# A change to a kernel

A Trainium2 kernel in Tile for eight cores. Each change is traced through the code before it is run; then its result is given, and at the end why.

## The inputs

From the reference program:

~~~python
kernel_name = 'mk_recurrent_d1_jaxref_r4_0cc78c'
_drawn_inputs = setup_float32
def setup_float32(seed: int=0):
    np.random.seed(seed)
    _w = jnp.asarray
    def _L0_attn_setup():
        import jax, jax.numpy as jnp
        import numpy as np
        B, S, D = (2, 512, 1024)
        NH, NKV = (32, 8)
        HD = D // NH
        NREP = NH // NKV
        SCALE = HD ** (-0.5)
        key = jax.random.key(0)
        kx, kq, kk, kv, ko = jax.random.split(key, 5)
        s = 0.02
        return {'x': jax.random.normal(kx, (B, S, D), dtype=jnp.float32), 'wq': jax.random.normal(kq, (D, NH * HD), dtype=jnp.float32) * s, 'wk': jax.random.normal(kk, (D, NKV * HD), dtype=jnp.float32) * s, 'wv': jax.random.normal(kv, (D, NKV * HD), dtype=jnp.float32) * s, 'wo': jax.random.normal(ko, (NH * HD, D), dtype=jnp.float32) * s}
    _L0_attn_in = _L0_attn_setup()
    def _L0_ffn_setup():
        import jax, jax.numpy as jnp
        import numpy as np
        B, S, D, O, E, R = (2, 1024, 1024, 1024, 8, 16)
        TOP_K = 2
        SCALING = 32.0 / 16.0
        key = jax.random.key(0)
        k = jax.random.split(key, 6)
        x = jax.random.normal(k[0], (B, S, D), dtype=jnp.float32)
        W_base = jax.random.normal(k[1], (O, D), dtype=jnp.float32) * 0.02
        b_base = jax.random.normal(k[2], (O,), dtype=jnp.float32) * 0.02
        W_router = jax.random.normal(k[3], (E, D), dtype=jnp.float32) * 0.01
        lora_A = jax.random.normal(k[4], (E, R, D), dtype=jnp.float32) * (1.0 / np.sqrt(D))
        lora_B = jax.random.normal(k[5], (E, O, R), dtype=jnp.float32) * 0.02
        return {'x': x, 'W_base': W_base, 'b_base': b_base, 'W_router': W_router, 'lora_A': lora_A, 'lora_B': lora_B}
    _L0_ffn_in = _L0_ffn_setup()
    _d = {'L0_attn_x': _L0_attn_in['x'], 'L0_attn_wq': _L0_attn_in['wq'], 'L0_attn_wk': _L0_attn_in['wk'], 'L0_attn_wv': _L0_attn_in['wv'], 'L0_attn_wo': _L0_attn_in['wo'], 'L0_ffn_W_base': _L0_ffn_in['W_base'], 'L0_ffn_b_base': _L0_ffn_in['b_base'], 'L0_ffn_W_router': _L0_ffn_in['W_router'], 'L0_ffn_lora_A': _L0_ffn_in['lora_A'], 'L0_ffn_lora_B': _L0_ffn_in['lora_B']}
    _x0 = _d['L0_attn_x']
    _d['L0_attn_x'] = jax.random.normal(jax.random.fold_in(jax.random.key(0), 1), (2, 2048, 1024), dtype=_x0.dtype)
    del _x0
    return _d
def setup_float32(seed=0):
    import zlib
    import numpy as np
    out = dict(_drawn_inputs(seed))
    spreads = {}
    factors = {'L0_attn_wq': 8.0,
     'L0_attn_wk': 8.0,
     'L0_attn_wv': 3.862,
     'L0_attn_wo': 3.914,
     'L0_ffn_W_base': 4.694,
     'L0_ffn_b_base': 25.433,
     'L0_ffn_W_router': 8.0,
     'L0_ffn_lora_A': 8.0,
     'L0_ffn_lora_B': 8.0}
    for name, (base, spread) in spreads.items():
        noise = np.random.default_rng([zlib.crc32(name.encode()), seed]).standard_normal(out[name].shape)
        drawn = base * np.exp(spread * noise) if base else spread * noise
        out[name] = jnp.asarray(drawn.astype(out[name].dtype))
    for name, factor in factors.items():
        out[name] = (out[name] * factor).astype(out[name].dtype)
    return out
def setup_inputs():
    return {k: jnp.asarray(v).astype(jnp.bfloat16) for k, v in setup_float32(0).items()}
~~~

## The kernel

This version passes the check below. Parts that the changes do not touch are left out, as marked.

~~~python
import concourse.bass as bass
import concourse.tile as tile
from concourse import mybir
BF = mybir.dt.bfloat16
F32 = mybir.dt.float32
U32 = mybir.dt.uint32
AF = mybir.ActivationFunctionType
ALU = mybir.AluOpType
AX = mybir.AxisListType
ALL = ("core_a", "core_b", "hbm")
GROUP = [list(range(8))]
SCALE = 32.0 ** -0.5
SHIFT = 70.0 / SCALE
NEG = -1.0e30
WARM = 2
LOW = 1.0e-30
LASTPM = 1.001
def input_shard_spec():
    return {
        "L0_attn_wq": (None, ALL),
        "L0_attn_wk": (None, ALL),
        "L0_attn_wv": (None, ALL),
        "L0_ffn_W_base": (ALL, None),
        "L0_ffn_b_base": (ALL,),
        "L0_ffn_lora_B": (None, ALL, None),
    }
def kernel(tc, ins, outs):
# ... lines 28 to 31 left out
    row0 = pid * 128 + (pid // 4) * 1536
    from contextlib import ExitStack
    with ExitStack() as es:
        pool = lambda name, bufs: es.enter_context(tc.sbuf_pool(name=name, bufs=bufs))
        cst = pool("cst", 1)
        big = pool("big", 3)
        wk2 = pool("wk2", 2)
# ... lines 39 to 44 left out
        def T(p, shape, dt, name, tag=None):
            return p.tile(shape, dt, name=name, tag=tag or name)
        E = mybir.EngineType
# ... lines 48 to 50 left out
        def load_x(p):
            if p < 3:
                nc.sync.dma_start(out=xo[p][:], in_=x[bass.ds(row0 + p * 512, 128), :])
            else:
                for b in range(2):
                    nc.sync.dma_start(out=xo[p][64 * b:64 * b + 64, :], in_=x[bass.ds(pid * 64 + 2048 * b + 1536, 64), :])
        def halves_x():
            for b in range(2):
                for n in range(2):
                    nc.sync.dma_start(out=xo[3][64 * n:64 * n + 64, 512 * b:512 * b + 512], in_=x[bass.ds(pid * 64 + 2048 * b + 1536, 64), 512 * n:512 * n + 512])
# ... lines 61 to 71 left out
        def gate_load(t):
            nc.gpsimd.memset(t, 0.0)
        def base_loads():
            gate_load(wb_in[:, 0:1])
            nc.sync.dma_start(out=wb_in[:], in_=ins["L0_ffn_W_base"][:, :])
            nc.sync.dma_start(out=lb_in[:], in_=ins["L0_ffn_lora_B"][:, :, :].rearrange("e o r -> o e r"))
            nc.sync.dma_start(out=bcol[:], in_=ins["L0_ffn_b_base"][:].rearrange("(o a) -> o a", a=1))
        def lora_loads():
            gate_load(xo[2][:, 0:1])
            load_x(2)
            nc.sync.dma_start(out=la_in[:], in_=ins["L0_ffn_lora_A"][:, :, :].flatten_outer_dims())
            nc.sync.dma_start(out=wr_in[:], in_=ins["L0_ffn_W_router"][:, :])
            load_x(3)
        wo = T(cst, [128, 8, 1024], BF, "wo")
        def const(shape, dt, name, fill, *sels, eng=None):
            t = T(cst, shape, dt, name)
            (eng or nc.gpsimd).memset(t[:], fill)
            for pattern, cmp, v, base, cm, rows in sels:
                nc.gpsimd.affine_select(out=t[rows, :], in_=t[rows, :], pattern=pattern, compare_op=cmp, fill=v, base=base, channel_multiplier=cm)
            return t
        def zeros(shape, name, eng):
            t = T(cst, shape, BF, name)
            fl = t[:]
            if len(shape) == 3:
                fl = fl.rearrange("p a b -> p (a b)")
            eng.memset(fl.bitcast(U32), 0)
            return t
# ... lines 99 to 103 left out
        KT = [zeros([128, 4, 128], f"KT{b}", nc.vector) for b in range(2)]
        mbt = [zeros([128, 4, 128], f"mbt{b}", nc.vector) for b in range(2)]
        KA = [T(cst, [128, 2048], BF, f"KA{b}") for b in range(2)]
        for b in range(2):
            nc.gpsimd.memset(KA[b][:].bitcast(U32), 0x3F803F80)
        QA = [[None, None], [None, None]]
        V = [T(cst, [128, 16, 34], BF, f"V{b}") for b in range(2)]
        xT = [T(cst, [128, 9, 128], BF, f"xT{p}") for p in range(4)]
        RS = [T(cst, [128, 2], F32, f"RS{p}") for p in range(4)]
        VAL, VE, STT = {}, {}, {}
        def own_t(p, ks):
            if ks[0] == 0:
                PTR[p] = T(ps_s, [128, 8, 128], BF, "ptr", tag="pS")
            pt = PTR[p]
            for k in ks:
                nc.tensor.transpose(pt[:, k, :], xo[p][:, 128 * k:128 * k + 128], ident[:])
            nc.scalar.copy(xT[p][:, ks[0]:ks[-1] + 1, :], pt[:, ks[0]:ks[-1] + 1, :])
        PTR = {}
        def stat_half(p, h):
            if h == 0:
                STT[p] = T(sm, [128, 2, 6], F32, "st")
            nc.vector.bn_stats(STT[p][:, h, :], xo[p][:, 512 * h:512 * h + 512])
        def stat_pow(p):
            mv = T(sm, [128, 2], F32, "mv")
            nc.vector.bn_aggr(mv[:], STT[p][:])
            vals = T(cst, [128, 3], F32, f"vals{p}")
            ve = T(cst, [128, 1], F32, f"ve{p}")
            nc.vector.tensor_scalar(ve[:], mv[:, 1:2], 1e-5, None, op0=ALU.add)
            nc.gpsimd.tensor_tensor(vals[:, 1:2], ve[:], mhalf[:], op=ALU.pow)
            nc.vector.tensor_copy(vals[:, 0:1], mv[:, 0:1])
            nc.vector.tensor_copy(S9[p][:, 6:7], vals[:, 0:1])
            VAL[p], VE[p] = vals, ve
        def s9_step(p, n):
            vals, s9 = VAL[p], S9[p]
            if n == 0:
                nc.vector.tensor_tensor(vals[:, 2:3], VE[p][:], vals[:, 1:2], op=ALU.mult)
            elif n == 1:
                nc.vector.tensor_copy(s9[:, 0:3], vals[:])
            else:
                nc.vector.tensor_tensor(s9[:, 3:6], vals[:], s9[:, 0:3], op=ALU.subtract)
        def stat_rows(p, early=False):
            pt = T(ps_s, [128, 128], BF, "ptr1", tag="pS") if early else T(ps_m, [128, 128], BF, "ptr1", tag="m")
            nc.tensor.transpose(pt[:], S9[p][:], ident[:])
            return pt
        def stat_copy(p, pt):
            nc.vector.tensor_copy(xT[p][:, 8, :], pt[:])
        def stat_rs(p):
            nc.vector.tensor_copy(RS[p][:, 0:1], VAL[p][:, 1:2])
            nc.vector.tensor_scalar(RS[p][:, 1:2], VAL[p][:, 1:2], 0.5, None, op0=ALU.mult)
        def gather(*pairs, before=None, between=None, middle=None):
            with tc.collective(replica_groups=GROUP, shared_outs=[d[:] for d, _ in pairs], sems=len(pairs)) as cc:
                sems = cc.sems
                if before is not None:
                    before()
                incs = []
                for n, (dst, src) in enumerate(pairs):
                    incs.append(cc.remote_dma_broadcast_einops(dst[:].rearrange("p r k t -> p r (k t)"), src[:].rearrange("p k t -> p (k t)"), remote_sem=sems[n], repeat="R p f -> S p R f"))
                    if n == 0 and between is not None:
                        between()
                if middle is not None:
                    middle[0]()
                for n, (dst, src) in enumerate(pairs):
                    cc.wait_inc(sems[n], incs[n], acquire=[dst[:]])
                    if n == 0 and middle is not None:
                        middle[1]()
        xall = [T(big, [128, 8, 9, 128], BF, f"xa{p}", tag="big") for p in range(3)]
        C = {}
        w9 = T(cst, [128, 192], BF, "w9")
        wbT = T(cst, [128, 10, 128], BF, "wbT")
        def sum_columns(srcT, n, name):
            o9 = T(cst, [n, 128], BF, name)
            nc.vector.memset(o9[:].bitcast(U32), 0)
            pcs = T(ps_m, [n, 1], F32, "pcs", tag="m")
            for k in range(8):
                nc.tensor.matmul(pcs[:], srcT(k), onesq[:, 0:1], start=(k == 0), stop=(k == 7))
            cs = T(sm, [n, 1], F32, name + "s")
            nc.vector.tensor_scalar(cs[:], pcs[:], -1.0, None, op0=ALU.mult)
            nc.vector.tensor_copy(o9[:, 0:1], cs[:])
            nc.vector.tensor_copy(o9[:, 3:4], cs[:])
            nc.vector.tensor_tensor(o9[:, 6:7], cs[:], o9[:, 0:1], op=ALU.subtract)
            return o9
        def weight_sums():
            pc = T(ps_m, [128, 192], F32, "pc", tag="m")
            for k in range(8):
                nc.tensor.matmul(pc[:, 128:192], onesq[:], wkv[:, k, :], start=(k == 0), stop=(k == 7))
            for k in range(8):
                nc.tensor.matmul(pc[:, 0:128], onesq[:], wq[:, k, :], start=(k == 0), stop=(k == 7))
            return pc
        def weight_rows(pc):
            chi = T(cst, [128, 192], BF, "chi")
            nc.vector.tensor_copy(chi[:], pc[:])
            clo = T(cst, [128, 192], F32, "clo")
            nc.vector.tensor_tensor(clo[:], pc[:], chi[:], op=ALU.subtract)
            nc.vector.tensor_scalar(clo[:], clo[:], C["cB"][:], None, op0=ALU.mult)
            nc.vector.scalar_tensor_tensor(w9[:], chi[:], C["cA"][:], clo[:], op0=ALU.mult, op1=ALU.add)
        wball = T(cst, [128, 8, 10, 128], BF, "wball")
        laT = T(cst, [128, 9, 136], BF, "laT")
        PASS, LAT = 0.263, 0.22
        clk = {"pe": 0.0, "act": 0.0, "dve": 0.0}
        slots = [0.0, 0.0]
        INF = 1.0e9
        owner = [None]
        deferred = []
        def pe(us):
            clk["pe"] += us
        def dve(us, after=None):
            t = max(clk["dve"], clk["pe"] + LAT if after is None else after) + us
            clk["dve"] = t
            return t
        def act(us, after=None):
            t = max(clk["act"], clk["pe"] + LAT if after is None else after) + us
            clk["act"] = t
            return t
        def copy(out_, in_, act_us, dve_us, after=None):
            base = clk["pe"] + LAT if after is None else after
            if max(clk["act"], base) + act_us < max(clk["dve"], base) + dve_us:
                nc.scalar.copy(out_, in_)
                return act(act_us, after)
            nc.vector.tensor_copy(out_, in_)
            return dve(dve_us, after)
        def take():
            i = min((0, 1), key=lambda j: slots[j])
            slots[i] = INF
            return i
        def free(t, i):
            slots[i] = t + LAT
        def close():
            owner[0] = None
        QS, RB, KVS, QT, MT, KVT = {}, {}, {}, {}, {}, {}
        LATE = []
        def tok(p, b, k):
            return xall[p][:, :, k, 64 * b:64 * b + 64] if p == 3 else xall[p][:, 4 * b:4 * b + 4, k, :]
        def project_kv(p, pre=None):
# ... lines 237 to 274 left out
            def spread_kt(b):
                kr = slice(64 * b, 64 * b + 32)
                for g in range(4):
                    nc.vector.tensor_copy(KT[b][32 * g:32 * g + 32, g, :], kvs[kr, 0:128])
                dve(0.4)
            def spread(b):
                kr = slice(64 * b, 64 * b + 32)
                nc.vector.tensor_copy(KA[b][0:32, c], kvs[kr, :])
                nc.vector.tensor_copy(KA[b][64:96, c], kvs[kr, :])
                dve(0.4)
# ... lines 285 to 294 left out
            else:
                LATE.extend([lambda: spread(0), lambda: spread_kt(1), lambda: spread(1)])
            KVS[p], KVT[p] = kvs, t
        def project_v(p):
            yield 1, "small", KVT[p]
            sl = take()
            kvs = KVS[p]
            pv = T(ps_m, [128, 4, 4, 32], BF, "pvt", tag="m")
            for j in range(4):
                nc.tensor.transpose(pv[:, j, :, :].rearrange("t a d -> t (a d)"), kvs[:, 128 * j:128 * j + 128], ident[:])
            for bb in range(2):
                nc.vector.tensor_copy(V[bb][:, 4 * p:4 * p + 4, 0:32], pv[:, :, 2 * bb + 1, :])
            free(dve(0.3), sl)
        def project_q(p, b, pre=None):
            c = slice(512 * p, 512 * p + 512)
            if pre is None:
                yield 3, "acc", 0
                sl = take()
                pq = T(ps_m, [128, 512], F32, "pq", tag="m")
            else:
                yield 5, None, 0
                sl, pq = None if b else 1, pre
            for k in range(4 if pre is not None else 0, 9):
                nc.tensor.matmul(pq[:], wq[:, k, :] if k < 8 else w9[:, 0:128], tok(p, b, k), start=(k == 0), stop=(k == 8))
                if k % 3 == 2 and k < 8 and pre is None:
                    yield 3, None, 0
            close()
            qs = T(wk2, [128, 512], BF, f"qs{b}")
            nc.vector.tensor_tensor(qs[:], pq[:], RB[b, p][:], op=ALU.mult)
            t = dve(0.6)
            if sl is not None:
                free(t, sl)
            for h in range(4):
                if p == 0 and b == 1:
                    nc.gpsimd.tensor_copy(QA[b][h // 2][64 * (h % 2):64 * (h % 2) + 32, c], qs[32 * h:32 * h + 32, :])
                elif p < 3:
                    nc.scalar.copy(QA[b][h // 2][64 * (h % 2):64 * (h % 2) + 32, c], qs[32 * h:32 * h + 32, :])
                    act(0.52, t + LAT)
                else:
                    nc.vector.tensor_copy(QA[b][h // 2][64 * (h % 2):64 * (h % 2) + 32, c], qs[32 * h:32 * h + 32, :])
                    dve(0.2)
            QS[b, p], QT[b, p] = qs, t + LAT
        def standin(p, b):
            qs = QS[b, p]
            c = slice(512 * p, 512 * p + 512)
            mx = T(sm, [128, 4, 4], F32, "mx")
            first = p == 0 and b == 0
            if first:
                sa = T(ps_s, [128, 1024], F32, "psxa", tag="pS")
            groups = [(0,), (1,), (2, 3)] if p == 0 else [(0, 1), (2, 3)]
            todo = []
            for grp in groups:
                small = not first or grp[0] == 2
                yield 1, "small" if small else None, QT[b, p]
                sl = take() if small else None
                diag = p == 0 and grp[0] == 0
                nk = 128 if diag else 64
                n = len(grp) * 4 * nk
                if not small:
                    ps = sa[:, 512 * grp[0]:512 * grp[0] + n]
                else:
                    ps = T(ps_m, [128, n], F32, "psx", tag="m")[:]
                ps = ps.rearrange("p (a h k) -> p a h k", h=4, k=nk)
                for j, i in enumerate(grp):
                    nc.tensor.matmul(ps[:, j], qs[:, 128 * i:128 * i + 128], KT[b][:, :, 0:nk], start=True, stop=True)
                def reduce(grp=grp, ps=ps, diag=diag, sl=sl):
                    if diag:
                        tmp = T(ft, [128, 4, 128], F32, "tmpm", tag="f")
                        nc.vector.tensor_tensor(tmp[:], ps[:, 0], cmask[:].rearrange("p (o q) -> p o q", o=1).to_broadcast([128, 4, 128]), op=ALU.add)
                        nc.vector.tensor_reduce(mx[:, 0, :], tmp[:], axis=AX.X, op=ALU.max)
                        dve(0.6)
                    else:
                        nc.vector.tensor_reduce(mx[:, grp[0]:grp[0] + len(grp), :], ps, axis=AX.X, op=ALU.max)
                    t = dve(0.6)
                    if sl is not None:
                        free(t, sl)
                if first:
                    todo.append(reduce)
                else:
                    reduce()
            for fn in todo:
                fn()
            yield from shift_rows(p, b, mx, SHIFT)
        def shift_rows(p, b, mx, shift):
            c = slice(512 * p, 512 * p + 512)
# ... lines 380 to 396 left out
            free(t, sl)
            MT[p, b] = t + LAT
        def exact_rows(p, b):
            mx = T(sm, [128, 4, 4], F32, "mx")
            for i in range(4):
                for h in range(4):
# ... lines 403 to 416 left out
                    nc.vector.tensor_reduce(mx[:, i, h:h + 1], part[:, 0:p + 1 + (i > 0)], axis=AX.X, op=ALU.max)
            yield from shift_rows(p, b, mx, 0.0)
        attT = {}
        acc = {}
        PT = {}
        def units_of(p, b):
            us = []
            for kb in range(4 * p):
                for pr in range(2):
                    us.append([(kb, pr, 0, 0)])
            d = 4 * p
            us += [[(d, pr, 0, 0)] for pr in range(2)]
            us += [[(d + 3, pr, 384, 0), (d + 1, pr, 128, 128)] for pr in range(2)]
            us += [[(d + 2, 0, 256, 0), (d + 2, 1, 256, 256)]]
            return us
        def scores(p, b, unit):
            pS = T(ps_s, [128, 2, 512], F32, "pS")
            P = T(ptp, [128, 2, 512], BF, "P")
# ... lines 435 to 452 left out
            def clamp():
                n = len(diag)
                st = diag[1] - diag[0] if n == 2 else 128
                v = P[:].rearrange("p g (c q) -> p g c q", q=st)[:, :, 0:n, 0:128]
                nc.vector.tensor_tensor(v, v, dmask[:].rearrange("p (a c q) -> p a c q", a=1, c=1).to_broadcast([128, 2, n, 128]), op=ALU.min)
# ... lines 458 to 477 left out
        AT = {}
        def normalise(p, b, parts):
            if (p, b) not in AT:
                AT[p, b] = (T(wk2, [128, 4, 4, 32], BF, "at"), T(sm, [128, 4, 4, 1], F32, "rl"))
            at, rl = AT[p, b]
            for i in parts:
                sl = slice(2 * i, 2 * i + 2)
                nc.vector.reciprocal(rl[:, sl], acc[i][:, :, :, 32:33])
                nc.vector.tensor_tensor(at[:, sl], acc[i][:, :, :, 0:32], rl[:, sl].to_broadcast([128, 2, 4, 32]), op=ALU.mult)
# ... lines 487 to 495 left out
            def running_min():
                nc.vector.tensor_tensor(flag[:], flag[:], rl[:].rearrange("p a b c -> p (a b c)"), op=ALU.min)
# ... lines 498 to 515 left out
        G = [T(cst, [128, 1024], BF, f"G{p}") for p in range(4)]
# ... lines 517 to 529 left out
            t = dve(0.6)
            fi = T(sm, [128, 2], F32, "fi")
            nc.vector.tensor_copy(fi[:], i8[:, 0:2])
            e1 = T(sm, [128, 8], F32, "e1")
            nc.vector.tensor_scalar(e1[:], iota8[:], fi[:, 0:1], None, op0=ALU.is_equal)
            e2 = T(sm, [128, 8], F32, "e2")
            nc.vector.tensor_scalar(e2[:], iota8[:], fi[:, 1:2], None, op0=ALU.is_equal)
            dve(0.3)
            th = T(sm, [128, 1], F32, "th")
            nc.scalar.activation(th[:], d[:], AF.Tanh, scale=0.5)
            yield 0, None, act(0.25, t) + LAT
            w1 = T(sm, [128, 2], F32, "w1")
            nc.vector.tensor_scalar(w1[:, 0:1], th[:], 1.0, None, op0=ALU.add)
            nc.vector.tensor_scalar(w1[:, 1:2], th[:], -1.0, 1.0, op0=ALU.mult, op1=ALU.add)
            nc.vector.tensor_scalar(e1[:], e1[:], w1[:, 0:1], None, op0=ALU.mult)
            wt = T(sm, [128, 8], F32, "wt")
            nc.vector.scalar_tensor_tensor(wt[:], e2[:], w1[:, 1:2], e1[:], op0=ALU.mult, op1=ALU.add)
            hw = T(sm, [128, 8, 16], BF, "hw")
            nc.vector.tensor_tensor(hw[:], pr_[:, 0:128].rearrange("p (e r) -> p e r", e=8), wt[:].rearrange("p (e o) -> p e o", o=1).to_broadcast([128, 8, 16]), op=ALU.mult)
            t = dve(0.5)
            free(t, sl)
            yield 0.3, "small", t + LAT
            sl = take()
            hT = T(sm, [128, 128], BF, "hT")
            pth = T(ps_m, [128, 128], BF, "pth", tag="m")
            nc.tensor.transpose(pth[:], hw[:].rearrange("p e r -> p (e r)"), ident[:])
            nc.vector.tensor_copy(hT[:], pth[:])
            th_ = dve(0.15) + LAT
            free(th_, sl)
            if p == 3:
                for b in range(2):
                    for n in range(2):
                        nc.vector.tensor_copy(RSB[b][64 * n:64 * n + 64, :], RS[3][64 * b:64 * b + 64, :])
                halves_x()
                dve(0.3)
            for n in range(2):
                yield 3, "acc", 0
                sl = take()
                pf = T(ps_m, [128, 512], F32, "pf", tag="m")
                def add(w, k, **flags):
                    if p == 3:
                        for m in range(2):
                            nc.tensor.matmul(pf[64 * m:64 * m + 64, :], w[:, 64 * n:64 * n + 64], wball[:, 4 * m:4 * m + 4, k, :], **flags)
                    else:
                        nc.tensor.matmul(pf[:], w, wball[:, 4 * n:4 * n + 4, k, :], **flags)
                for k in range(8):
                    add(xT[p][:, k, :], k, start=(k == 0), stop=False)
                    if k == 2:
                        yield 3, None, 0
                    if k == 5:
                        yield 4, None, th_
                add(xT[p][:, 8, :], 9, start=False, stop=False)
                add(hT[:], 8, start=False, stop=True)
                close()
                tt = T(ft, [128, 512], F32, "tt", tag="f")
                nc.scalar.activation(tt[:], pf[:], AF.Tanh, scale=(RSB[n] if p == 3 else RS[p])[:, 1:2])
                yield 0, None, act(0.49) + LAT
                nc.vector.scalar_tensor_tensor(G[p][:, 512 * n:512 * n + 512], tt[:], 1.0, pf[:], op0=ALU.add, op1=ALU.mult)
                free(dve(0.6), sl)
            gated.add(p)
        gated, wo_loaded, lora_done = set(), [], []
        RSB = [T(cst, [128, 2], F32, f"RSB{b}") for b in range(2)]
        AR = {}
        def exchange(p):
            ar = T(wk2, [128, 8, 128], BF, "ar")
            AR[p] = ar
            with tc.collective(replica_groups=GROUP, shared_outs=[ar[:]], sems=1) as cc:
                (s,) = cc.sems
                inc = cc.remote_dma_broadcast_einops(ar[:], attT[p][:].rearrange("p b (j t) -> p (b j) t", t=128), remote_sem=s, rearrange="R p S f -> S p R f")
                cc.wait_inc(s, inc, acquire=[ar[:]])
        def exchange_half(b):
            ar = T(wk2, [128, 8, 66], BF, "arh", tag="ar")
            AR[3, b] = ar
            with tc.collective(replica_groups=GROUP, shared_outs=[ar[:]], sems=1) as cc:
                (s,) = cc.sems
                inc = cc.remote_dma_broadcast_einops(ar[:], attT[3][:, b], remote_sem=s, rearrange="R p S f -> S p R f")
                cc.wait_inc(s, inc, acquire=[ar[:]])
        def finish_half(b):
            ar = AR[3, b]
            yo = T(wk2, [128, 512], BF, "yoh", tag="yo")
            yield 3, "acc", XT[3, b]
            sl = take()
            pp = T(ps_m, [128, 512], F32, "pp", tag="m")
            for k in range(8):
                for n in range(2):
                    nc.tensor.matmul(pp[64 * n:64 * n + 64, :], ar[:, k, 0:64], wo[:, k, 512 * n:512 * n + 512], start=(k == 0), stop=(k == 7))
                if k % 3 == 2:
                    yield (3 if k == 2 else 2), None, 0
            close()
            parts = 2 if b == 1 else 1
            w = 512 // parts
            oa = [T(big, [128, 8, w], BF, f"oah{b}", tag="big") for _ in range(parts)]
            with tc.collective(replica_groups=GROUP, shared_outs=[o[:] for o in oa], sems=parts) as cc:
                incs = []
                for m in range(parts):
                    c = slice(512 * b + w * m, 512 * b + w * m + w)
                    v = slice(w * m, w * m + w)
                    y = T(ft, [128, w], F32, "y", tag="f")
                    nc.vector.scalar_tensor_tensor(y[:], pp[:, v], RSB[b][:, 0:1], G[3][:, c], op0=ALU.mult, op1=ALU.mult)
                    free(dve(0.6 / parts), sl)
                    nc.vector.tensor_tensor(yo[:, v], y[:], xo[3][:, c], op=ALU.add)
                    dve(0.6 / parts)
                    incs.append(cc.remote_dma_broadcast_einops(oa[m][:], yo[:, v], remote_sem=cc.sems[m], repeat="R p f -> S p R f"))
                for m in range(parts):
                    cc.wait_inc(cc.sems[m], incs[m], acquire=[oa[m][:]])
            for m in range(parts):
                for n in range(2):
                    nc.sync.dma_start(out=out[b, 1536:2048, 512 * n + w * m:512 * n + w * m + w].rearrange("(r t) o -> t r o", t=64), in_=oa[m][64 * n:64 * n + 64, :, :])
        def finish(p):
            ar = AR[p]
            yo = T(wk2, [128, 1024], BF, "yo")
            for n in range(2):
                cols = slice(512 * n, 512 * n + 512)
                yield 3, "acc", XT[p]
                sl = take()
                pp = T(ps_m, [128, 512], F32, "pp", tag="m")
                for k in range(8):
                    nc.tensor.matmul(pp[:], ar[:, k, :], wo[:, k, cols], start=(k == 0), stop=(k == 7))
                    if k % 3 == 2:
                        yield (3 if k == 2 else 2), None, 0
                close()
                y = T(ft, [128, 512], F32, "y", tag="f")
                nc.vector.scalar_tensor_tensor(y[:], pp[:], RS[p][:, 0:1], G[p][:, cols], op0=ALU.mult, op1=ALU.mult)
                free(dve(0.6), sl)
                nc.vector.tensor_tensor(yo[:, cols], y[:], xo[p][:, cols], op=ALU.add)
                dve(0.6)
            oa = T(big, [128, 8, 1024], BF, f"oa{p}", tag="big")
            with tc.collective(replica_groups=GROUP, shared_outs=[oa[:]], sems=1) as cc:
                (s,) = cc.sems
                inc = cc.remote_dma_broadcast_einops(oa[:], yo[:], remote_sem=s, repeat="R p f -> S p R f")
                cc.wait_inc(s, inc, acquire=[oa[:]])
            for b in range(2):
                nc.sync.dma_start(out=out[b, 512 * p:512 * p + 512, :].rearrange("(j t) o -> t j o", t=128), in_=oa[:, 4 * b:4 * b + 4, :])
        def load_wo():
            yield 0, None, 0
            nc.vector.tensor_copy(wo[:, 0, 0:1], QS[0, 1][:, 0:1])
            dve(0.07)
            nc.sync.dma_start(out=wo[:], in_=ins["L0_attn_wo"][:, :].rearrange("(k p) c -> p k c", p=128))
            wo_loaded.append(1)
        def lora_weights():
            yield 2, "small", 13.5
            sl = take()
            pt = T(ps_m, [128, 8, 128], BF, "ptr", tag="m")
            for k in range(8):
                nc.tensor.transpose(pt[:, k, :], la_in[:, 128 * k:128 * k + 128], ident[:])
            nc.vector.tensor_copy(laT[:, 0:8, 0:128], pt[:])
            free(dve(0.6), sl)
            yield 1, "small", 0
            sl = take()
            pt = T(ps_m, [128, 8, 8], BF, "ptr8", tag="m")
            for k in range(8):
                nc.tensor.transpose(pt[:, k, :], wr_in[:, 128 * k:128 * k + 128], ident[0:8, 0:8])
            nc.vector.tensor_copy(laT[:, 0:8, 128:136], pt[:])
            free(dve(0.1), sl)
            yield 1, "small", clk["dve"] + LAT
            sl = take()
            la9 = sum_columns(lambda k: laT[:, k, 0:128], 128, "la9")
            free(dve(0.2), sl)
            dve(0.6)
            yield 1, "small", 0
            sl = take()
            wr9 = sum_columns(lambda k: laT[:, k, 128:136], 8, "wr9")
            free(dve(0.2), sl)
            t = dve(0.6)
            yield 1, "small", t + LAT
            sl = take()
            pt = T(ps_m, [128, 136], BF, "ptr3", tag="m")
            nc.tensor.transpose(pt[:, 0:128], la9[:], ident[:])
            nc.tensor.transpose(pt[:, 128:136], wr9[:], ident[0:8, 0:8])
            nc.vector.tensor_copy(laT[:, 8, :], pt[:])
            free(dve(0.15), sl)
            lora_done.append(1)
        def run(*gens):
            for g in gens:
                for _ in g:
                    pass
        def base_weights():
            yield 2, None, 7.0
            pt = T(ps_s, [128, 8, 128], BF, "ptr", tag="pS")
            for k in range(8):
                nc.tensor.transpose(pt[:, k, :], wb_in[:, 128 * k:128 * k + 128], ident[:])
            nc.scalar.copy(wbT[:, 0:8, :], pt[:])
            act(0.904)
            yield 0.5, "small", clk["act"] + LAT
            sl = take()
            o9 = sum_columns(lambda k: wbT[:, k, :], 128, "wb9")
            free(dve(0.2), sl)
            t = dve(0.4)
            nc.vector.tensor_copy(o9[:, 2:3], bcol[:])
            nc.vector.tensor_copy(o9[:, 5:6], bcol[:])
            t = dve(0.15)
            yield 0.5, "small", t + LAT
            sl = take()
            pt = T(ps_m, [128, 2, 128], BF, "ptr2", tag="m")
            nc.tensor.transpose(pt[:, 0, :], lb_in[:].rearrange("o e r -> o (e r)"), ident[:])
            nc.tensor.transpose(pt[:, 1, :], o9[:], ident[:])
            nc.vector.tensor_copy(wbT[:, 8:10, :], pt[:])
            free(dve(0.2), sl)
            gather((wball, wbT))
            WT.append(max(clk["pe"] + 2.0, GT[1]) + 7.3)
            yield from own_piece(2)
        def own_piece(p):
            yield 2, "small", 15.0
            sl = take()
            pt = T(ps_m, [128, 8, 128], BF, "ptr", tag="m")
            for k in range(8):
                nc.tensor.transpose(pt[:, k, :], xo[p][:, 128 * k:128 * k + 128], ident[:])
            free(copy(xT[p][:, 0:8, :], pt[:], 0.904, 1.13), sl)
            stat_half(p, 0)
            dve(0.6, 0)
            yield 0, None, 0
            stat_half(p, 1)
            stat_pow(p)
            t = dve(1.0, 0) + 0.7
            yield 0, None, t
            for n in range(3):
                s9_step(p, n)
            stat_rs(p)
            t = dve(0.7)
            yield 0.3, "small", t + LAT
            sl = take()
            stat_copy(p, stat_rows(p))
            free(dve(0.13), sl)
            gather((xall[p], xT[p]))
            gathered.add(p)
            GT[p] = max(clk["pe"] + 2.0, WT[0] if p == 2 else GT[2]) + (7.0 if p == 3 else 7.5)
        def last_piece():
            xall.append(T(big, [128, 8, 9, 128], BF, "xa3", tag="big"))
            yield from own_piece(3)
        def pieces(t, ks):
            return t[:, :, ks.start:ks.stop, :].rearrange("p r k t -> p r (k t)")
        def send(cc, n, dst, src, ks):
            return cc.remote_dma_broadcast_einops(pieces(dst, ks), src[:, ks.start:ks.stop, :].rearrange("p k t -> p (k t)"), remote_sem=cc.sems[n], repeat="R p f -> S p R f")
        LO, HI, ALLK = range(0, 4), range(4, 9), range(0, 9)
        with tc.collective(replica_groups=GROUP, shared_outs=[xall[0][:], xall[1][:]], sems=3) as cc:
            own_t(0, range(0, 4))
            stat_half(0, 0)
            stat_half(0, 1)
            own_t(0, range(4, 8))
            inc0 = send(cc, 0, xall[0], xT[0], LO)
            gate_load(xo[1][:, 0:1])
            load_x(1)
            stat_pow(0)
            for n in range(3):
                s9_step(0, n)
            stat_copy(0, stat_rows(0))
            inc1 = send(cc, 1, xall[0], xT[0], HI)
            base_loads()
            C["cA"] = const([128, 1], F32, "cA", 0.0, ([[0, 1]], ALU.not_equal, -1.0, 0, 1, full), ([[0, 1]], ALU.not_equal, -1.0, -3, 1, full))
            C["cB"] = const([128, 1], F32, "cB", 0.0, ([[0, 1]], ALU.not_equal, -1.0, -6, 1, full))
            pc = weight_sums()
            C["sel"] = const([128, 128], BF, "sel", 0.0, ([[0, 128]], ALU.not_equal, 1.0, -1, 1, full), ([[0, 128]], ALU.not_equal, 1.0, -4, 1, full))
            weight_rows(pc)
            stat_rs(0)
            QA[0][0] = zeros([128, 2048], "QA00", nc.gpsimd)
            warm = T(ps_s, [128, 512], F32, "warm", tag="pS")
            for _ in range(WARM):
                nc.tensor.matmul(warm[:], ident[:], KA[0][:, 0:512], start=True, stop=True)
            cc.wait_inc(cc.sems[0], inc0, acquire=[pieces(xall[0], LO)])
            early = {}
            take()
            early["kv"] = T(ps_m, [128, 512], F32, "pkv", tag="m")
            for k in LO:
                for b in range(2):
                    nc.tensor.matmul(early["kv"][64 * b:64 * b + 64, :], wkv[:, k, :], tok(0, b, k), start=(k == 0), stop=False)
            own_t(1, range(0, 8))
            for b in range(2):
                early[b] = T(ps_m if b == 0 else ps_s, [128, 512], F32, "pq", tag="pS" if b else "m")
                for k in LO:
                    nc.tensor.matmul(early[b][:], wq[:, k, :], tok(0, b, k), start=(k == 0), stop=False)
            take()
            stat_half(1, 0)
            stat_half(1, 1)
            stat_pow(1)
            for n in range(3):
                s9_step(1, n)
            stat_copy(1, stat_rows(1, early=True))
            stat_rs(1)
            inc2 = send(cc, 2, xall[1], xT[1], ALLK)
            lora_loads()
            QA[0][1] = zeros([128, 2048], "QA01", nc.gpsimd)
            C["cmask"] = const([128, 128], F32, "cmask", 0.0, ([[-1, 128]], ALU.is_ge, NEG, 0, 1, full))
            for b in range(2):
                nc.gpsimd.memset(V[b][:, :, 32:34], 2.0)
            for pr in range(2):
                QA[1][pr] = zeros([128, 2048], f"QA1{pr}", nc.gpsimd)
            g0, g1 = slice(0, 64), slice(64, 128)
            C["MA"] = const([128, 128], BF, "MA", 1.0, *[([[1, 128]], ALU.is_ge, 0.0, -1, -2, g) for g in (g0, g1)])
            C["MB"] = const([128, 128], BF, "MB", -30000.0, *[([[-1, 128]], ALU.is_ge, 0.0, 0, 2, g) for g in (g0, g1)])
            C["dmask"] = const([128, 128], BF, "dmask", 3.0e38, ([[1, 128]], ALU.is_ge, 0.0, 0, -1, full))
            C["zero"] = const([128, 128], BF, "zero", 0.0)
            C["flag"] = const([128, 16], F32, "flag", 1.0)
            C["iota8"] = T(cst, [128, 8], F32, "iota8")
            nc.gpsimd.iota(C["iota8"][:], pattern=[[1, 8]], base=0, channel_multiplier=0, allow_small_or_imprecise_dtypes=True)
            cc.wait_inc(cc.sems[1], inc1, acquire=[pieces(xall[0], HI)])
            cc.wait_inc(cc.sems[2], inc2, acquire=[xall[1][:]])
        sel, cA, cB, cmask, MA, MB, dmask, zero, flag, iota8 = (C[n] for n in ("sel", "cA", "cB", "cmask", "MA", "MB", "dmask", "zero", "flag", "iota8"))
        prologue.close()
        main = ExitStack()
        main.enter_context(tc.manual_schedule(engines={E.PE, E.Activation, E.DVE, E.Pool}))
        flag, iota8 = C["flag"], C["iota8"]
        GT, XT, WT = {0: 0.0, 1: 11.0, 2: INF, 3: INF}, {}, []
        gathered = {1}
        units = [(p, b, u) for p in range(4) for b in range(2) for u in units_of(p, b)]
        N = len(units)
        start = {}
        for i, (p, b, u) in enumerate(units):
            start.setdefault((p, b), i)
        class Stream:
            def __init__(self, loose):
                self.loose = loose
                self.items = []
                self.cur = None
                self.next = None
            def add(self, when, make, need=None):
                self.items.append((when, make, need))
            def head(self, i):
                while self.cur is None and self.items:
                    able = [n for n, (when, make, need) in enumerate(self.items) if i >= when and (need is None or need())]
                    if not able or (able[0] and not self.loose):
                        return None
                    self.cur = self.items.pop(able[0])[1]()
                    self.next = next(self.cur, None)
                    if self.next is None:
                        self.cur = None
                return self.next if self.cur is not None else None
            def step(self):
                pe(self.next[0] * PASS)
                self.next = next(self.cur, None)
                if self.next is None:
                    self.cur = None
        ST = {n: Stream(n == "B") for n in "NSLAB"}
        def start_time(n, i):
            h = ST[n].head(i)
            if h is None:
                return INF
            if h[1] == "acc" and owner[0] not in (None, n):
                return INF
            t = h[2]
            if h[1] is not None:
                t = max(t, min(slots))
            return t
        def do(n):
            h = ST[n].next
            if h[1] == "acc":
                owner[0] = n
            ST[n].step()
        exp_done, pv_ready, clamps = {}, {}, []
        pvq = []
        state = {"i": 0, "norm": 0.0, "passes": 0.0}
        def run_clamps(force=None):
            while clamps and (clamps[0][1] <= clk["pe"] + 0.1 or (force is not None and clamps[0][0] <= force)):
                j, t, fn = clamps.pop(0)
                fn()
                pv_ready[j] = dve(0.33, t) + LAT
        def do_scores(n):
            for _ in range(n):
                i = state["i"]
                p, b, u = units[i]
                for j in (i - 2,):
                    if j in exp_done:
                        clk["pe"] = max(clk["pe"], exp_done[j] + 0.1)
                fn = scores(p, b, u)
                pe(0.263 + (0.109 if _ == 0 else 0))
                exp_done[i] = act(0.904)
                pv_ready[i] = exp_done[i] + LAT
                if fn is not None:
                    clamps.append((i, exp_done[i] + LAT, fn))
                    pv_ready[i] = INF
                pvq.append(i)
                state["i"] += 1
            pe(0.109)
        def scores_time():
            i = state["i"]
            if i >= N or len(pvq) > 4:
                return INF
            t = 0.0
            for j in (i, min(i + 1, N - 1)):
                p, b, u = units[j]
                if (p, b) not in MT:
                    return INF
                t = max(t, MT[p, b])
            if i >= 2:
                t = max(t, exp_done[i - 2], exp_done[i - 1] - 0.45)
            return t
        def do_pv():
            j = pvq.pop(0)
            run_clamps(j)
            p, b, u = units[j]
            values(p, b, u)
            pe(0.2)
            early = (p, b) == (3, 1)
            if early and u[0][0] == 4 * p + 3 and u[0][1] == 1:
                run_clamps(N)
                normalise(p, b, (0,))
                t = dve(0.5) + LAT
                ST["N"].add(0, lambda: to_features(p, b, t, (0,)))
            if u[0][0] == 4 * p + 2:
                parts = (1,) if early else (0, 1)
                normalise(p, b, parts)
                t = dve(0.5 * len(parts)) + LAT
                state["norm"] = t
                ST["N"].add(0, lambda: to_features(p, b, t, parts))
                XT[(p, b) if p == 3 else p] = t + 6.0
        def pv_time():
            if not pvq:
                return INF
            j = pvq[0]
            if j != state["i"] - 1 or True:
                t = pv_ready[j]
            p, b, u = units[j]
            if t >= INF:
                t = exp_done[j] + 0.7
            if u[0][0] == 0 and u[0][1] == 0:
                t = max(t, state["norm"])
            return t
        def keep_warm(n):
            warm = T(ps_m, [128, 512], F32, "warm", tag="m")
            for _ in range(n):
                nc.tensor.matmul(warm[:], ident[:], KA[0][:, 0:512], start=True, stop=True)
            pe(n * PASS)
        S = ST["S"]
        def drive(gen, last=False):
            for passes, kind, ready in gen:
                if last and passes == LASTPM:
                    return ready
                clk["pe"] = max(clk["pe"], ready, min(slots) if kind else 0.0)
                pe(passes * PASS)
        clk["pe"] = 3.6
        drive(project_kv(0, early["kv"]))
        drive(project_q(0, 0, early[0]))
        drive(project_q(0, 1, early[1]))
        first_standin = standin(0, 0)
        ready = drive(first_standin, last=True)
        L = ST["L"]
        L.cur = base_weights()
        L.next = next(L.cur)
        L.step()
        S.cur, S.next = first_standin, (LASTPM, "small", ready)
        ST["A"].add(0, lambda: project_v(0))
        S.add(0, lambda: standin(0, 1))
        for p in range(1, 4):
            w = start[p - 1, 0]
            ST["A"].add(w, lambda p=p: project_kv(p), lambda p=p: p in gathered)
            ST["A"].add(w, lambda p=p: project_v(p))
            for b in range(2):
                ST["A"].add(w, lambda p=p, b=b: project_q(p, b))
                S.add(w, lambda p=p, b=b: standin(p, b), lambda p=p, b=b: (b, p) in QS)
        B = ST["B"]
        ST["L"].add(0, last_piece, lambda: (1, 0) in QS)
        GATE_AT = (2, 22, 27, 135)
        FINISH_AT = (0, 78, 122)
        B.add(0, lambda: finish_half(0), lambda: (3, 0) in AR and 3 in gated)
        for p in (2, 1, 0):
            B.add(FINISH_AT[p], lambda p=p: finish(p), lambda p=p: p in AR and p in gated and wo_loaded)
        B.add(0, lora_weights, lambda: (0, 0) in MT)
        B.add(0, load_wo, lambda: (0, 1) in QS and WT)
        for p in range(4):
            B.add(GATE_AT[p], lambda p=p: gate(p, WT[0]), lambda p=p: WT and lora_done)
        PACE = {0: 3.17, 1: 2.14, 2: 2.51, 3: 2.07}
        CAP = 0.00
        passes = 0.0
        target = 0.0
        while state["i"] < N or pvq or any(ST[n].head(N) is not None or ST[n].items for n in "NSLAB"):
            i = state["i"]
            now = clk["pe"]
            run_clamps()
            ts = scores_time()
            tv = pv_time()
            tf = {n: start_time(n, i) for n in "NSLAB"}
            lim = now + 0.02
            pick = None
            paced = passes >= target or i >= N
            if ts <= lim and paced:
                pick = "scores"
            elif len(pvq) > 3 and tv <= lim:
                pick = "pv"
            else:
                for n in "NLSAB":
                    if tf[n] <= lim:
                        pick = n
                        break
                if pick is None and tv <= lim:
                    pick = "pv"
                if pick is None:
                    cand = [(tv + 0.01, "pv"), (ts, "scores")] + [(tf[n], n) for n in "NSLAB"]
                    t, pick = min(cand)
                    assert t < INF, (i, N, pvq, tf, slots, owner)
                    clk["pe"] = max(now, t)
            if pick == "scores":
                n = 2 if i + 1 < N else 1
                target += n * PACE[units[i][0]]
                passes = max(passes, target - CAP)
                do_scores(n)
                if i >= N - 9:
                    keep_warm(2)
            elif pick == "pv":
                do_pv()
            else:
                passes += ST[pick].next[0]
                do(pick)
        keep_warm(6)
        run(finish_half(1))
        fs = T(sm, [128, 1], F32, "fs")
        nc.vector.tensor_reduce(fs[:], AR[3, 1][:, :, 64], axis=AX.X, op=ALU.add)
        fb = T(sm, [128, 1], BF, "fb")
        nc.vector.tensor_copy(fb[:], fs[:])
        pn = T(ps_m, [1, 1], F32, "pn", tag="m")
        nc.tensor.matmul(pn[:], fb[:], onesq[:, 0:1], start=True, stop=True)
        count = T(sm, [1, 1], mybir.dt.int32, "count")
        nc.vector.tensor_copy(count[:], pn[:])
        main.close()
        flagged = nc.values_load(count[0:1, 0:1], min_val=0, max_val=1024)
        with tc.If(flagged > 0):
            exact.append(1)
            for d in (AR, AT, PT):
                d.clear()
            for p in range(4):
                for b in range(2):
                    run(exact_rows(p, b))
                    for u in units_of(p, b):
                        clamp = scores(p, b, u)
                        if clamp is not None:
                            clamp()
                        values(p, b, u)
                    normalise(p, b, (0, 1))
                    run(to_features(p, b, 0.0, (0, 1)))
                    if p == 3:
                        run(finish_half(b))
                if p < 3:
                    run(finish(p))
~~~

## The check

Each version is built for the chip and then run in the instruction-level simulator with its race detector on. The run must end, and the outputs must be finite and agree with the reference within bounds. A version can fail by a data race, a semaphore race, a deadlock, NaN or inf, wrong values, a read of memory that it has not written, or a refusal by the build. The simulator fills memory that was never written with NaN and refuses most reads of bytes that still belong to an earlier tile. Tile gives a tile its slot at its first write; tiles of one tag take their slots in the order in which the code first writes them, while other ready work may be reordered; a deadlock over slots is found when the kernel is built. The race detector takes semaphore waits and drains, with what follows from them, as order. Queue order serves between TensorE's matmuls and transposes, except in the row-tile case below; on another engine it does not order a compute instruction's write after an earlier compute instruction's read, whatever the distance. It also counts as data races, when nothing orders them, two engines on one PSUM bank and 32-partition quadrant, reads included; two matmuls from different row tiles of one tiling mode into one bank and quadrant; and two Pool instructions in which different Q7 cores both read or both write the same 16 partitions, the cores being counted from each operand's start partition. A wait on an engine's compute instruction covers its earlier compute instructions. Most reads of SBUF or PSUM bytes last written under another tensor's name are refused, padding included.

## Change 1, to the kernel above

~~~diff
--- before.py
+++ after.py
@@ -727,7 +727,6 @@
             free(dve(0.2), sl)
             gather((wball, wbT))
             WT.append(max(clk["pe"] + 2.0, GT[1]) + 7.3)
-            yield from own_piece(2)
         def own_piece(p):
             yield 2, "small", 15.0
             sl = take()
@@ -976,18 +975,19 @@
                 ST["A"].add(w, lambda p=p, b=b: project_q(p, b))
                 S.add(w, lambda p=p, b=b: standin(p, b), lambda p=p, b=b: (b, p) in QS)
         B = ST["B"]
-        ST["L"].add(0, last_piece, lambda: (1, 0) in QS)
-        GATE_AT = (2, 22, 27, 135)
-        FINISH_AT = (0, 78, 122)
+        ST["L"].add(0, lambda: own_piece(2), lambda: (0, 1) in MT)
+        ST["L"].add(0, last_piece, lambda: (1, 0) in MT)
+        GATE_AT = (0, 32, 31, 78)
+        FINISH_AT = (0, 115, 135)
         B.add(0, lambda: finish_half(0), lambda: (3, 0) in AR and 3 in gated)
         for p in (2, 1, 0):
             B.add(FINISH_AT[p], lambda p=p: finish(p), lambda p=p: p in AR and p in gated and wo_loaded)
-        B.add(0, lora_weights, lambda: (0, 0) in MT)
+        B.add(0, lora_weights, lambda: (0, 1) in MT)
         B.add(0, load_wo, lambda: (0, 1) in QS and WT)
         for p in range(4):
             B.add(GATE_AT[p], lambda p=p: gate(p, WT[0]), lambda p=p: WT and lora_done)
-        PACE = {0: 3.17, 1: 2.14, 2: 2.51, 3: 2.07}
-        CAP = 0.00
+        PACE = {0: 4.70, 1: 0.62, 2: 1.77, 3: 1.87}
+        CAP = 15.13
         passes = 0.0
         target = 0.0
         while state["i"] < N or pvq or any(ST[n].head(N) is not None or ST[n].items for n in "NSLAB"):
~~~

### Trace

1. The diff, hunk by hunk.
 - `base_weights` loses `yield from own_piece(2)`. This moves the PE, DVE, ACT and collective work that writes `xT[2]`, `RS[2]` and `xall[2]` (tag `big`, 3 slots) and takes one tag `m` bank at a time.
 - Stream L gains `own_piece(2)` behind `(0, 1) in MT`; `last_piece` (tile `xa3`, tag `big`) is now behind `(1, 0) in MT`.
 - `GATE_AT` becomes `(0, 32, 31, 78)` and `FINISH_AT` becomes `(0, 115, 135)`. These move the reads of `xT[p]`, `wball`, `AR[p]` (tag `ar` in `wk2`) and the writes of `oa{p}` (tag `big`).
 - `lora_weights` is now behind `(0, 1) in MT`.
 - `PACE` and `CAP` change the order in which work is emitted.

2. Unit indices. `units_of(p, b)` gives `8p + 5` units: 5, 13, 21 and 29. The starts are (0,0)=0, (0,1)=5, (1,0)=10, (1,1)=23, (2,0)=36, (2,1)=57, (3,0)=78, (3,1)=107, and N=136. `do_scores(2)` keeps `i` even.

3. The new L conditions. `MT` is keyed `(p, b)` and `QS` is keyed `(b, p)`. `(0, 1) in MT` is set by `standin(0, 1)`, which stream S runs without needing piece 2. `(1, 0) in MT` follows `project_kv(1)`, whose need `1 in gathered` holds from `gathered = {1}`, then `project_q(1, 0)` and `standin(1, 0)`. None of these needs piece 2 or 3, so the driver's `assert t < INF` meets no circle here.

4. Does `gate(2)` read `xT[2]` before `own_piece(2)` writes it? The gate condition is only `WT and lora_done` with `i >= 31`. `(0, 1) in MT` is needed by i=4, because `scores_time` looks at units 4 and 5. About 26 further units lie before i=31, at 0.904 of modelled ACT time each, and `for n in "NLSAB"` puts L before B. The piece's own ready time is 15.0. The gap is wide, so `gate(2)` comes later. `gate(3)` at i>=78 is certain: unit 78 needs `MT[3, 0]`, hence `project_kv(3)` and `3 in gathered`, which `own_piece(3)` adds after `stat_rs(3)` and the `xT[3]` writes.

5. `CAP`. With 0.00, `passes = max(passes, target - CAP)` made `paced` always true. With 15.13, scores lose first place while `passes < target`, and ready work on the other streams or `pv` goes first. Scores can still be chosen through `cand`. The queue bound is unchanged: `len(pvq) > 4` stops scores, so `pvq` never exceeds 6.

6. Slots of tag `m`. `take`, `free` and `min(slots)` still admit two open tiles. `keep_warm(2)` takes a bank outside that count from i>=127. By then A, S and L are finished, and B holds at most one open tile. N has no work for (3,1) before the pv of unit 134, after all scores. One bank therefore remains, and nothing fails here.

7. Tag `big`, three slots, write order `xa0, xa1, xa2, xa3, oa...`. The reads of `xa0` are emitted in the early `drive` calls, so `xa3` can take its slot. `oa0` comes after attention of p=0 is complete. It could precede `xa3` only if `finish(0)` ran before `last_piece`; it would then use `xa0`'s free slot, and `xa3` could follow `oa0` or `xa1`. No circle appears.

8. Tag `ar`. `wk2 = pool("wk2", 2)` gives two slots. `exchange` writes `T(wk2, [128, 8, 128], BF, "ar")`, and `exchange_half` uses `tag="ar"` as well. The write order is ar0, ar1, ar2, ar(3,0), ar(3,1). The readers that release them are the matmuls `ar[:, k, :]` in `finish(p)` and `ar[:, k, 0:64]` in `finish_half(b)`, and for ar(3,1) also the `tensor_reduce` into `fs`.
 - ar2 needs ar0 released: `finish(0)` may run from i=0, so this holds once it is gated and `wo` is loaded.
 - ar(3,0) needs ar1 or ar2 released, hence the matmuls of `finish(1)` or `finish(2)`.
 - Before the change these were allowed from i=78 and i=122: `finish(1)` came before (3,0) ended, and `finish(2)` before (3,1) ended. Now they are allowed from i=115 and i=135.

9. When is ar(3,0) emitted? The last unit of (3,0) is index 106. Since `pvq` holds at most six units, its pv is emitted no later than i=112. Late in p=3 little work is left on the other streams, so `passes` lags `target`, `paced` is false, and ready pv work goes ahead of scores; the pv is more likely near i=108 to 110. `do_pv` then adds `to_features(3, 0, ...)` to N, ready after `dve(0.5 * 2) + LAT`, and N is first in the pick order. Its body is partly left out. `AR[3, 0]` is set inside `exchange_half(0)`, and from that moment the name is present even though the tile has no slot.

10. Which B item comes next? `start_time("B", i)` calls `head` on every trip. B is loose and takes `able[0]`, the first able item in list order. `finish_half(0)` is at the head of the list with `when` 0 and need `(3, 0) in AR and 3 in gated`. `gate(3)` is allowed from i=78 and costs about 25 passes against 1.87 per unit, so `3 in gated` should hold near i=95.
 - If `AR[3, 0]` appears at i=110 to 114, `finish(1)` is barred by 115 and `finish_half(0)` becomes `cur`. Its ready time `XT[3, 0]` (t + 6.0) lets scores go on past 115, but `cur` is not replaced.
 - If B is still in `gate(3)` at that moment, the next choice again finds `finish_half(0)` ahead of `finish(1)` in the list.
 - The only escape is a `head` call at i>=115 before `AR[3, 0]` exists. From i=112 that needs two more pairs of scores, about 3.6 of ACT time, before `to_features` finishes.

11. The circle. `tc.manual_schedule(engines={E.PE, ...})` keeps PE in written order. On PE, the matmuls of `finish_half(0)` precede those of `finish(1)` and `finish(2)`. They wait for the data of ar(3,0). Its first write, the broadcast, waits for a slot held by ar1 or ar2. Those are released only by matmuls that stand later on PE. Each waits on the other, and no reordering of other engines breaks it. Could ar0 offer a third place? The tag has two slots and ar2 already holds ar0's, so it could not.

12. ar(3,1) for comparison: `finish(2)` from i=136 still runs inside the loop, while `run(finish_half(1))` comes after it. PE reaches the release of ar2 first, so this alone would not lock.

13. Remaining places. `lora_weights` behind `(0, 1) in MT` sets `lora_done` later, but `gate` waits for that list. `tt` and `tmpm` share tag `f`; the gates now start after both p=0 stand-ins, so they do not overlap. The exact branch clears `AR` and calls `finish(p)` in order.

14. Weighing. No data race or early read was found. The fault met first is the slot circle on tag `ar`: `finish_half(0)` is written before `finish(1)` with both slots held. It rests on the driver's modelled timing between i=106 and 115, which is narrow only if the left-out `to_features` is slow. The forecast is a deadlock over slots found at the build.

Verdict before the run: it deadlocks (chance of passing: 10 in 100).

### Result

The version deadlocked.

~~~text
concourse.bass_interp.DeadlockException: Deadlock detected!
Tile arh_2957 (needed by I-2958, InstRemoteDMABroadcastHostgenTriggerAnt from kernel.py::603) is waiting for a slot of tag 'ar' of pool 'wk2' (bufs=2); all of that tag's slots are held by ar_1602, ar_2426.
If the tiles on a line above must be live at the same time, raise bufs= for their tag or give some of them another tag.
Core 0, ins I-2959, InstRegisterAlu from kernel.py::603 deadlocked waiting for instruction I-2958, InstRemoteDMABroadcastHostgenTriggerAnt from kernel.py::603 to start in instruction I-2959
Core 0, ins I-2960, InstRemoteDMABroadcastHostgenTriggerAnt from kernel.py::605 deadlocked waiting for instruction I-2958, InstRemoteDMABroadcastHostgenTriggerAnt from kernel.py::603 to complete in instruction I-2960
Core 0, ins I-2960, InstRemoteDMABroadcastHostgenTriggerAnt from kernel.py::605 deadlocked waiting for instruction I-2959, InstRegisterAlu from kernel.py::603 to start in instruction I-2960
Core 0, ins I-2961, InstRemoteWaitInc from kernel.py::606 deadlocked waiting for instruction I-2960, InstRemoteDMABroadcastHostgenTriggerAnt from kernel.py::605 to complete in instruction I-2961
Core 0, ins I-2961, InstRemoteWaitInc from kernel.py::606 deadlocked waiting for instruction I-2958, InstRemoteDMABroadcastHostgenTriggerAnt from kernel.py::603 to start in instruction I-2961
Core 0, ins I-3043, InstMatmult from kernel.py::615 deadlocked waiting for instruction I-2961, InstRemoteWaitInc from kernel.py::606 to complete in instruction I-3043
Core 0, ins I-3044, InstMatmult from kernel.py::615 deadlocked waiting for instruction I-2961, InstRemoteWaitInc from kernel.py::606 to complete in instruction I-3044
Core 0, ins I-3044, InstMatmult from kernel.py::615 deadlocked waiting for instruction I-3043, InstMatmult from kernel.py::615 to start in instruction I-3044
[cut]
~~~

## Trying a fix

Steps 8 to 11 hold. `arh_2957` is ar(3,0), asked for by I-2958 in `exchange_half`. The holders `ar_1602` and `ar_2426` are ar1 and ar2. I-3043 is the matmul of `finish_half(0)`, ahead of `finish(1)` on PE. The 115 in `FINISH_AT` is the cause.

~~~diff
--- before.py
+++ after.py
@@ -979,5 +979,5 @@
         ST["L"].add(0, last_piece, lambda: (1, 0) in MT)
         GATE_AT = (0, 32, 31, 78)
-        FINISH_AT = (0, 115, 135)
+        FINISH_AT = (0, 78, 135)
         B.add(0, lambda: finish_half(0), lambda: (3, 0) in AR and 3 in gated)
         for p in (2, 1, 0):
~~~

From unit 78, `finish(1)` stands ahead of `gate(3)` in stream B, and units 78 to 106 leave room for its matmuls before ar(3,0) is asked for. That frees the slot of ar1. The tile ar(3,1) is served by `finish_half(0)` or `finish(2)`, both written inside the loop before `finish_half(1)`. The remaining risk is a fault hidden behind the first, such as a slot of tag `m` or `big` under the new pacing; a count gives none. Chance of passing: 82 in 100.

The patched version passed the check.

The run confirms that admitting `finish(1)` from 78 clears the slot circle; the patched version was not run on a chip. The patch cures the fault. It gives up the later start of `finish(1)`, one entry of `FINISH_AT`, and keeps 135 and the rest of the change. The forecast's "leave room" is an estimate that leans on left-out lines. That the order holds under other pacing is not proven.

## Why change 1 failed

The deciding rule is one slot per live tile of a tag. The message gives the two places and their holders; the order on PE comes from `tc.manual_schedule` and the written order. `cc.wait_inc` holds no engine: the matmuls of `finish_half(0)` wait because they read the buffer named in `acquire=`. Before the change, `FINISH_AT = (0, 78, 122)` admitted `finish(1)` from unit 78, early enough to be written before the exchange of (3,0).

On a chip. The build stops while the instructions are being ordered, so no program exists and nothing reaches a chip.

On a chip. The build stops while the instructions are being ordered, so no program exists and nothing reaches a chip.

The trace in hindsight. Steps 8 to 11 decided it. One detail of step 11 is off: the message puts the first need of the slot at an instruction of the `with tc.collective(...)` line, ahead of the broadcast; the cycle is the same. Step 4 is wrong to call `gate(3)` at i>=78 certain: `head` admits it when `i` is 78, before unit 78 is scored, so `MT[3, 0]` need not be set by then. The order was only likely, since `project_kv(3)` is allowed from i=36. Step 10's "only escape" holds only if `gate(3)` has started by then: were it unstarted at i>=115, `3 in gated` would be false, and `finish(1)` would be chosen first even with `AR[3, 0]` present.

The first result settles the doubt of steps 9 and 10: `finish_half(0)` was written before `finish(1)`. Their timing rested partly on left-out lines of `to_features` and `gate`; the 25 passes and "near i=95" were estimates, and the printed yields of `gate` give 20.3. Step 6 assumed two banks of tag `m`, whose pool line is left out. The patched version passed with the new gates, `PACE` and `CAP` kept, so none of them is a fault by itself beside `FINISH_AT[1] = 78`.

To carry over. When a change moves the consumers of a rotating tag on an engine with fixed order, list the tag's tiles in write order and check that, for each tile beyond `bufs`, the reads that free a slot are written on that engine before the reads of the new tile.
